# A change to a kernel

A Trainium2 kernel in Tile. Each change is traced through the code before it is run; then its result is given, and at the end why.

## The inputs

From the reference program:

~~~python
kernel_name = 'mk_adj_resnorm_d2_adj_64_6da680'
def setup_inputs(seed: int = 0):
    np.random.seed(seed)
    _w = jnp.asarray
    def _rec_inputs():
        import jax
        import jax.numpy as jnp
        _gk = jax.random.key(seed)
        x = -9.806e-05 + 1 * jax.random.normal(jax.random.fold_in(_gk, 1), (4096, 64), jnp.float32)
        _a = jax.random.bernoulli(jax.random.fold_in(_gk, 2), 0.00390625, (4096, 4096))
        _af = _a.astype(jnp.float32)
        adj = _af
        return x, adj
    x, adj = _rec_inputs()
    def _L0_gnn_setup():
        import jax, jax.numpy as jnp
        import numpy as np
        N, D_IN, D_OUT = (8192, 64, 64)
        MAX_NEIGH = 100
        DECAY = 0.5
        key = jax.random.key(seed)
        k1, k2, k3, k4 = jax.random.split(key, 4)
        stdv = 1.0 / np.sqrt(D_OUT)
        inputs = {'input': jax.random.normal(k1, (N, D_IN), dtype=jnp.float32), 'adj': jax.random.randint(k2, (N, N), 0, 2).astype(jnp.float32), 'weight': jax.random.uniform(k3, (D_IN, D_OUT), minval=-stdv, maxval=stdv, dtype=jnp.float32), 'bias': jax.random.uniform(k4, (D_OUT,), minval=-stdv, maxval=stdv, dtype=jnp.float32)}
        return inputs
    _L0_gnn_all = _L0_gnn_setup()
    _L0_gnn_in = {k: v for k, v in _L0_gnn_all.items() if k in ('weight', 'bias', )}
    del _L0_gnn_all
    def _L1_gnn_setup():
        import jax, jax.numpy as jnp
        import numpy as np
        N, D_IN, D_OUT = (16384, 64, 64)
        AVG_DEG = 32.0
        L2_EPS = 1e-12
        key = jax.random.key(seed)
        kx, ka, kw, kb = jax.random.split(key, 4)
        X = jax.random.normal(kx, (N, D_IN), dtype=jnp.float32)
        adj = (jax.random.uniform(ka, (N, N)) < AVG_DEG / N).astype(jnp.float32)
        bound = 1.0 / np.sqrt(2 * D_IN)
        W = jax.random.uniform(kw, (2 * D_IN, D_OUT), dtype=jnp.float32, minval=-bound, maxval=bound)
        b = jax.random.uniform(kb, (D_OUT,), dtype=jnp.float32, minval=-bound, maxval=bound)
        return {'X': X, 'adj': adj, 'W': W, 'b': b}
    _L1_gnn_all = _L1_gnn_setup()
    _L1_gnn_in = {k: v for k, v in _L1_gnn_all.items() if k in ('W', 'b', )}
    del _L1_gnn_all
    return {
        "x": x,
        "adj": adj,
        "L0_gnn_weight": _L0_gnn_in["weight"],
        "L0_gnn_bias": _L0_gnn_in["bias"],
        "L1_gnn_W": _L1_gnn_in["W"],
        "L1_gnn_b": _L1_gnn_in["b"],
    }
~~~

## The kernel

This version passes the check below.

~~~python
from collections import defaultdict
from contextlib import ExitStack
import concourse.bass as bass
import concourse.tile as tile
from concourse import mybir
from concourse.bass import ts
from concourse._compat import with_exitstack
F32 = mybir.dt.float32
BF16 = mybir.dt.bfloat16
FP16 = mybir.dt.float16
F8 = mybir.dt.float8e4
I16 = mybir.dt.int16
I32 = mybir.dt.int32
AF = mybir.ActivationFunctionType
ALU = mybir.AluOpType
AX = mybir.AxisListType
PE = mybir.EngineType.PE
ACT = mybir.EngineType.Activation
DVE = mybir.EngineType.DVE
POOL = mybir.EngineType.Pool
SP = mybir.EngineType.SP
P = 128
R = 512
TB = R // P
KB = 4
H = P // 2
MAX_NEIGH = 100
STEP = 128.0
W_EXP = 127 - MAX_NEIGH
LO = 2048.0
LN_EPS = 1e-5
L2_EPS = 1e-12
QUOTA = 4
KEPT = 4
@with_exitstack
def adj_resnorm_kernel(
    ctx: ExitStack,
    tc: tile.TileContext,
    x: bass.AP,
    x_pairs: bass.AP,
    adjT: bass.AP,
    w0: bass.AP,
    b0: bass.AP,
    w1: bass.AP,
    b1: bass.AP,
    out: bass.AP,
):
    nc = tc.nc
    D = w0.shape[0]
    NG, NK = adjT.shape[0], adjT.shape[1]
    NB = NK * KB
    NH = 2 * NB
    NS = NG * NK
    PSUM = bass.MemoryType.PSUM
    const = ctx.enter_context(tc.tile_pool(name="const", bufs=1))
    a16p = ctx.enter_context(tc.tile_pool(name="a16", bufs=23))
    a8p = ctx.enter_context(tc.tile_pool(name="a8", bufs=KEPT * (NK - KEPT)))
    wp = ctx.enter_context(tc.tile_pool(name="wp", bufs=2))
    epi = ctx.enter_context(tc.tile_pool(name="epi", bufs=2))
    one = ctx.enter_context(tc.tile_pool(name="one", bufs=3))
    small = ctx.enter_context(tc.tile_pool(name="small", bufs=2))
    ps_v = ctx.enter_context(tc.tile_pool(name="ps_v", bufs=2, space=PSUM))
    ps_a = ctx.enter_context(tc.tile_pool(name="ps_a", bufs=1, space=PSUM))
    ps_m = ctx.enter_context(tc.tile_pool(name="ps_m", bufs=2, space=PSUM))
    ctx.enter_context(tc.manual_schedule(engines={PE, ACT, DVE, POOL, SP}))
    chunks = []
    for g in range(NG):
        n = 1 if g == 0 else 2 if g < 4 else 4
        chunks += [[(g, k) for k in range(k0, k0 - n, -1)] for k0 in range(NK - 1, -1, -n)]
    steps = [s for c in chunks for s in c]
    when = {s: i for i, s in enumerate(steps)}
    A = [[None] * NK for _ in range(NG)]
    loads = iter(steps)
    def load_next(n=1, pieces=1):
        for _ in range(n):
            s = next(loads, None)
            if s is None:
                return
            g, k = s
            a = a16p.tile([P, KB, R], BF16, tag="a16", name=f"a16_{g}_{k}")
            for h in range(pieces):
                qs = slice(h * KB // pieces, (h + 1) * KB // pieces)
                nc.gpsimd.dma_start(out=a[:, qs, :], in_=adjT[g, k][:, qs, :])
            A[g][k] = a
    x1 = const.tile([P, NB, D], F32, name="x1")
    xhl = const.tile([P, NB, 2 * D], FP16, name="xhl")
    x1hl = const.tile([P, NB, 2 * D], FP16, name="x1hl")
    c1 = const.tile([P, NB, D], F32, name="c1")
    xp = c1
    def load_xp(k):
        nc.gpsimd.dma_start(out=xp[:, ts(k, KB), :], in_=x_pairs[:, ts(k, KB), :])
    def load_x(g):
        nc.gpsimd.dma_start(out=x1[:, ts(g, TB), :], in_=x[:, ts(g, TB), :])
    load_next(1, pieces=2)
    dist = epi.tile([P, P], I32, tag="hT", name="dist")
    nc.gpsimd.iota(dist, [[1, P]], base=0, channel_multiplier=-1)
    of_p = epi.tile([P, P], I32, tag="y", name="of_p")
    nc.gpsimd.iota(of_p, [[2, KB], [2 * KB, 16], [1, 2]], base=0, channel_multiplier=-1)
    of_m = epi.tile([P, P], I32, tag="z", name="of_m")
    nc.gpsimd.iota(of_m, [[4, 2], [1, 2], [2 * KB, 16], [2, 2]], base=0, channel_multiplier=-1)
    for k in range(NK - 1, 0, -2):
        load_xp(k)
        load_xp(k - 1)
        load_next()
    idle = epi.tile([P, R], BF16, tag="near", name="idle")
    nc.vector.memset(idle, 0.0)
    PW = 2 * NK - 2
    pick = const.tile([P, PW + 32], BF16, name="pick")
    nc.vector.memset(pick, 0.0)
    nc.vector.memset(pick[0:H, PW : PW + 1], 1.0)
    nc.vector.memset(pick[H:P, PW + 1 : PW + 2], 1.0)
    ones = const.tile([P, 1], BF16, name="ones")
    nc.vector.memset(ones, 1.0)
    zero = const.tile([P, 1], F32, name="zero")
    nc.vector.memset(zero, 0.0)
    eps_ln = const.tile([P, 1], F32, name="eps_ln")
    nc.vector.memset(eps_ln, LN_EPS)
    tri = const.tile([P, H], BF16, name="tri")
    ident = const.tile([P, P], F32, name="ident")
    nc.vector.tensor_scalar(ident, dist, 0.0, None, ALU.is_equal)
    for c in range(2):
        rows = slice(c * H, (c + 1) * H)
        nc.vector.tensor_scalar(tri[rows], dist[rows, rows], 0.0, -STEP, ALU.is_lt, ALU.mult)
        nc.vector.scalar_tensor_tensor(
            tri[rows], ident[rows, rows], STEP * MAX_NEIGH, tri[rows], ALU.mult, ALU.add
        )
    mine = const.tile([P, 2 * NK, H], BF16, name="mine")
    for q in range(KB):
        rows = slice(q * 32, (q + 1) * 32)
        one_hot = ident[rows, q * 32 : q * 32 + 2 * NK].unsqueeze(2).to_broadcast([32, 2 * NK, H])
        if q % 2:
            nc.scalar.mul(mine[rows], one_hot, STEP)
        else:
            nc.vector.tensor_scalar(mine[rows], one_hot, STEP, None, ALU.mult)
    has = epi.tile([P, P], BF16, tag="sq", name="has")
    nc.vector.tensor_scalar(has, of_p, 0.0, None, ALU.is_equal)
    past = epi.tile([P, P], BF16, tag="hT", name="past")
    nc.vector.tensor_scalar(past, of_m, 0.0, None, ALU.is_lt)
    pf = ps_m.tile([P, P], F32, tag="m", name="pf")
    nc.tensor.matmul(pf, lhsT=has[0:NH, :], rhs=past[0:NH, :], start=True, stop=True)
    further = const.tile([P, P], BF16, name="further")
    nc.vector.tensor_copy(further, pf)
    most = const.tile([P, 1], F32, name="most")
    nc.vector.memset(most, MAX_NEIGH)
    less = const.tile([P, 1], F32, name="less")
    nc.vector.memset(less, -STEP * MAX_NEIGH)
    w0_sb = const.tile([P, D], F32, name="w0_sb")
    wn_sb = const.tile([P, D], F32, name="wn_sb")
    w1_sb = const.tile([D + 1, 2 * D], F32, name="w1_sb")
    b0_sb = const.tile([P, D], F32, name="b0_sb")
    part = {}
    deg = const.tile([P, NB], F32, name="deg")
    least = const.tile([P, NB], F32, name="least")
    x1T = const.tile([D + 1, R], F32, name="x1T")
    nc.vector.memset(x1T[D : D + 1, :], 1.0)
    def load_weights():
        nc.sync.dma_start(out=w0_sb[0:D, :], in_=w0)
        nc.sync.dma_start(out=w0_sb[D:P, :], in_=w0)
        nc.sync.dma_start(out=b0_sb, in_=b0.partition_broadcast(P))
        nc.sync.dma_start(out=w1_sb[0:D, 0:D], in_=w1[0:D, :])
        nc.sync.dma_start(out=w1_sb[0:D, D : 2 * D], in_=w1[D : 2 * D, :])
        nc.sync.dma_start(out=w1_sb[D : D + 1, 0:D], in_=b1[None, :])
        nc.sync.dma_start(out=wn_sb[0:D, :], in_=w1[D : 2 * D, :])
        nc.sync.dma_start(out=wn_sb[D:P, :], in_=w1[D : 2 * D, :])
    xrs = {}
    def split_x(k):
        bs = ts(k, KB)
        nc.scalar.copy(xhl[:, bs, 0:D], xp[:, bs, :])
        xrs[k] = epi.tile([P, KB, D], F32, tag="z", name=f"xr_{k}")
        nc.gpsimd.tensor_tensor(xrs[k], xp[:, bs, :], xhl[:, bs, 0:D], ALU.subtract)
    def split_x_low(k):
        nc.vector.tensor_scalar(xhl[:, ts(k, KB), D : 2 * D], xrs[k], LO, None, ALU.mult)
    def prepare():
        nc.vector.tensor_scalar(w0_sb[0:D, :], w0_sb[0:D, :], 2.0**W_EXP, None, ALU.mult)
        nc.vector.tensor_scalar(w0_sb[D:P, :], w0_sb[D:P, :], 2.0**W_EXP / LO, None, ALU.mult)
        nc.vector.memset(w1_sb[D : D + 1, D : 2 * D], 0.0)
    def prepare_last():
        nc.vector.tensor_scalar(wn_sb[D:P, :], wn_sb[D:P, :], 1.0 / LO, None, ALU.mult)
    def add_b0(g):
        xs = x1[:, ts(g, TB), :]
        nc.gpsimd.tensor_tensor(xs, xs, b0_sb.unsqueeze(1).to_broadcast([P, TB, D]), ALU.add)
    cnt = {}
    cs = {}
    near = {}
    def count(g, k, first, last):
        if first:
            cnt[g] = ps_m.tile([P, R], F32, tag="m", name=f"cnt_{g}_{k}")
        for q in range(KB):
            nc.tensor.matmul(
                cnt[g][q * 32 : (q + 1) * 32, :],
                lhsT=pick[:, PW - 2 * k : PW - 2 * k + 32],
                rhs=A[g][k][:, q, :],
                start=first,
                stop=last,
            )
        if last:
            new = one.tile([P, R], BF16, tag="cs", name=f"cs_{g}_{k}")
            if g in cs:
                nc.vector.tensor_tensor(new, cnt[g], cs[g], ALU.add)
            else:
                nc.vector.tensor_copy(new, cnt[g])
            cs[g] = new
    def spread(g, k):
        pr = ps_m.tile([P, R], F32, tag="m", name=f"rep_{g}_{k}")
        nc.tensor.matmul(pr, lhsT=further, rhs=cs[g], start=True, stop=True)
        near[g] = epi.tile([P, R], BF16, tag="near", name=f"near_{g}_{k}")
        nc.scalar.activation(near[g], pr, AF.Relu, bias=most, scale=-1.0)
    halves = [slice(0, H), slice(H, P)]
    def weigh(g, k, nr):
        w = wp.tile([P, KB, R], I16, tag="w", name=f"w_{g}_{k}")
        v = [ps_v.tile([P, 2, R], F32, tag="v", name=f"v_{g}_{k}_{i}") for i in range(2)]
        for i in range(2):
            for r in range(2):
                for c in range(2):
                    nc.tensor.matmul(
                        v[i][halves[c], r, :],
                        lhsT=tri[halves[r], :],
                        rhs=A[g][k][halves[r], 2 * i + c, :],
                        start=True,
                        stop=False,
                    )
        for i in range(2):
            for r in range(2):
                rows = slice((2 * i + r) * 32, (2 * i + r + 1) * 32)
                nc.tensor.matmul(
                    v[i][:, r, :],
                    lhsT=mine[rows, 2 * k : 2 * k + 2, :],
                    rhs=nr[rows, :],
                    start=False,
                    stop=True,
                )
        nc.scalar.activation(w[:, 0:2, :], v[0], AF.Relu, bias=less)
        nc.vector.tensor_scalar(w[:, 2:4, :], v[1], -STEP * MAX_NEIGH, 0.0, ALU.add, ALU.max)
        return w
    acc0 = {}
    def gather(g, k, w):
        if k == NK - 1:
            acc0[g] = ps_a.tile([P, R], F32, tag="acc0", name=f"acc0_{g}")
        for q in range(KB):
            b = k * KB + q
            nc.tensor.matmul(
                acc0[g],
                lhsT=xhl[:, b, :],
                rhs=w[:, q, :].bitcast(BF16),
                start=(k, q) == (NK - 1, 0),
                stop=(k, q) == (0, KB - 1),
            )
    def second(acc, g, b, first, last):
        nc.tensor.matmul(acc, lhsT=x1hl[:, b, :], rhs=A[g][b // KB][:, b % KB, :], start=first, stop=last)
    to_keep = [(g, k, h) for g in range(KEPT) for k in range(NK - 1, KEPT - 1, -1) for h in range(2)]
    kept = {}
    def keep_next():
        if not to_keep:
            return
        g, k, h = to_keep.pop(0)
        if h == 0:
            kept[g, k] = a8p.tile([P, KB, R], F8, tag="a8", name=f"a8_{g}_{k}")
        qs = slice(h * KB // 2, (h + 1) * KB // 2)
        nc.scalar.copy(kept[g, k][:, qs, :], A[g][k][:, qs, :], saturate=False)
        if h == 1:
            A[g][k] = kept[g, k]
    jobs = [(0, 0, 2), (1, 0, 2), (2, 0, 2), (3, 0, 3), (2, 2, 4), (0, 2, 4), (1, 2, 4)]
    jobs += [(g, 0, g) for g in range(4, NG - 1)]
    have = {g: 0 for g in range(NG)}
    acc1 = {}
    todo = [(g, b, b == k0 * KB, b == k1 * KB - 1) for g, k0, k1 in jobs for b in range(k0 * KB, k1 * KB)]
    def ready(i, g, b):
        k = b // KB
        return i >= NK * (k + 1) + 7 and i >= when[g, k]
    def evict_part(g):
        acc = acc1.pop(g)
        if g in part:
            nc.vector.tensor_tensor(part[g], acc, part[g], ALU.add)
        else:
            part[g] = const.tile([P, R], F32, name=f"part_{g}")
            nc.vector.tensor_copy(part[g], acc)
    def some_sums(i, n):
        done = None
        while n and todo and done is None and ready(i, todo[0][0], todo[0][1]):
            g, b, first, last = todo.pop(0)
            if first:
                acc1[g] = ps_a.tile([P, R], F32, tag="acc1", name=f"acc_part_{g}_{b}")
            second(acc1[g], g, b, first, last)
            have[g] = b // KB + 1
            n -= 1
            if last:
                done = g
        return done
    ep = {}
    def root_a(v, eps, name):
        s = small.tile([P, v.shape[1]], F32, tag="s", name=f"s_{name}")
        nc.scalar.activation(s, v, AF.Sqrt, bias=eps)
        return s
    def root_b(s, v, eps, name):
        q = small.tile([P, v.shape[1]], F32, tag="q", name=f"q_{name}")
        nc.vector.tensor_tensor(q, s, s, ALU.mult)
        nc.vector.scalar_tensor_tensor(q, q, eps, v, ALU.add, ALU.add)
        r = small.tile([P, v.shape[1]], F32, tag="r", name=f"r_{name}")
        nc.vector.reciprocal(q, q)
        nc.vector.scalar_tensor_tensor(r, s, 2.0, q, ALU.mult, ALU.mult)
        return r
    def moments(y, name):
        n = y.shape[1]
        st = small.tile([P, n, 6], F32, tag="st", name=f"st_{name}")
        mv = small.tile([P, n, 2], F32, tag="mv", name=f"mv_{name}")
        for t in range(n):
            nc.vector.bn_stats(st[:, t, :], y[:, t, :])
        for t in range(n):
            nc.vector.bn_aggr(mv[:, t, :], st[:, t, :])
        return mv
    def first_hT(g):
        ep["hT", g] = epi.tile([P, R], F32, tag="hT", name=f"hT0_{g}")
        nc.scalar.copy(ep["hT", g], acc0[g])
    def first_pz(g):
        pz = ep["pz", g] = ps_m.tile([P, TB, D + 1], F32, tag="m", name=f"pz0_{g}")
        for t in range(TB):
            nc.tensor.matmul(pz[:, t, 0:D], lhsT=ep["hT", g][:, ts(t, P)], rhs=w0_sb, start=True, stop=True)
        for t in range(TB):
            nc.tensor.matmul(pz[:, t, D : D + 1], lhsT=cs[g][:, ts(t, P)], rhs=ones, start=True, stop=True)
    def first_y(g):
        pz = ep["pz", g]
        y = ep["y", g] = epi.tile([P, TB, D], F32, tag="y", name=f"y0_{g}")
        nc.vector.tensor_tensor(y, pz[:, :, 0:D], x1[:, ts(g, TB), :], ALU.add)
        nc.vector.tensor_scalar(deg[:, ts(g, TB)], pz[:, :, D], 1.0, 1.0, ALU.add, ALU.max)
    def first_mv(g):
        ep["mv", g] = moments(ep["y", g], f"l0_{g}")
    def first_least(g):
        m = least[:, ts(g, TB)]
        nc.vector.tensor_scalar(m, deg[:, ts(g, TB)], L2_EPS, None, ALU.mult)
        nc.vector.tensor_tensor(m, m, m, ALU.mult)
    def first_s(g):
        ep["s", g] = root_a(ep["mv", g][:, :, 1], eps_ln, f"l0_{g}")
    def first_r(g):
        ep["r", g] = root_b(ep["s", g], ep["mv", g][:, :, 1], eps_ln, f"l0_{g}")
    def first_x1(g):
        mv, y, r = ep["mv", g], ep["y", g], ep["r", g]
        for t in range(TB):
            nc.vector.tensor_scalar(
                x1[:, g * TB + t, :], y[:, t, :], mv[:, t, 0:1], r[:, t : t + 1], ALU.subtract, ALU.mult
            )
    def first_hi(g):
        nc.scalar.copy(x1hl[:, ts(g, TB), 0:D], x1[:, ts(g, TB), :])
    def first_xl(g):
        xl = ep["xl", g] = epi.tile([P, TB, D], F32, tag="z", name=f"xl_{g}")
        nc.vector.tensor_tensor(xl, x1[:, ts(g, TB), :], x1hl[:, ts(g, TB), 0:D], ALU.subtract)
    def first_lo(g):
        nc.scalar.mul(x1hl[:, ts(g, TB), D : 2 * D], ep["xl", g], LO)
    def first_px(g):
        px = ep["px", g] = ps_m.tile([D, R], F32, tag="m", name=f"px_{g}")
        for t in range(TB):
            nc.tensor.transpose(px[:, ts(t, P)], x1[:, g * TB + t, :], ident)
    def first_x1T(g):
        nc.scalar.copy(x1T[0:D, :], ep["px", g])
    def first_pu(g):
        pu = ep["pu", g] = ps_m.tile([P, TB, 2 * D], F32, tag="m", name=f"pu_{g}")
        for t in range(TB):
            nc.tensor.matmul(pu[:, t, :], lhsT=x1T[:, ts(t, P)], rhs=w1_sb, start=True, stop=True)
    def first_c1(g):
        pu = ep["pu", g]
        t1 = epi.tile([P, TB, D], F32, tag="sq", name=f"t1_{g}")
        nc.vector.tensor_tensor(t1, pu[:, :, 0:D], deg[:, ts(g, TB)].unsqueeze(2).to_broadcast([P, TB, D]), ALU.mult)
        nc.vector.tensor_tensor(c1[:, ts(g, TB), :], pu[:, :, D : 2 * D], t1, ALU.add)
    hooks = defaultdict(list)
    def at(i, engine, fn, *args):
        hooks[i, engine].append((fn, args))
    def run(i, engine):
        for fn, args in hooks.pop((i, engine), []):
            fn(*args)
    for k in range(NK):
        i = when[0, k]
        at(i, POOL, split_x, k)
        at(i, DVE, split_x_low, k)
    at(NK - 2, DVE, prepare)
    at(2 * NK + 2, DVE, prepare_last)
    for g in range(NG):
        at(g, POOL, load_x, g)
        at(NK + g, POOL, add_b0, g)
    for g in range(NG - 1):
        i = NK * (g + 1)
        at(i + 1, ACT, first_hT, g)
        at(i + 1, PE, first_pz, g)
        at(i + 2, DVE, first_y, g)
        at(i + 3, DVE, first_mv, g)
        at(i + 4, ACT, first_s, g)
        at(i + 4, DVE, first_r, g)
        at(i + 5, DVE, first_x1, g)
        at(i + 5, DVE, first_least, g)
        at(i + 6, ACT, first_hi, g)
        at(i + 6, DVE, first_xl, g)
        at(i + 6, PE, first_px, g)
        at(i + 7, ACT, first_lo, g)
        at(i + 7, ACT, first_x1T, g)
        at(i + 7, PE, first_pu, g)
        at(i + 8, DVE, first_c1, g)
    pi = ps_m.tile([P, R], F32, tag="m", name="pi")
    for i in range(12):
        nc.tensor.matmul(pi, lhsT=idle[:, 0:P], rhs=idle, start=True, stop=True)
    count(0, NK - 1, True, True)
    nc.vector.memset(w0_sb, 0.0)
    load_weights()
    spread(0, NK - 1)
    held = None
    for c, chunk in enumerate(chunks):
        ahead = chunks[c + 1] if c + 1 < len(chunks) else []
        n, m = len(chunk), len(ahead)
        shares = [ahead[i * m // n : (i + 1) * m // n] for i in range(n)]
        for i in range(0, n - 1, 2):
            shares[i : i + 2] = [shares[i] + shares[i + 1], []]
        nr = near[chunk[0][0]]
        for (g, k), share in zip(chunk, shares):
            i = when[g, k]
            run(i, ACT)
            run(i, POOL)
            load_next()
            for s in share:
                count(*s, s == ahead[0], s == ahead[-1])
            w = weigh(g, k, nr)
            done = some_sums(i, QUOTA)
            if share and share[-1] == ahead[-1]:
                spread(*ahead[-1])
            if i >= NK:
                keep_next()
            if held is not None:
                gather(*held)
            held = (g, k, w)
            run(i, PE)
            run(i, DVE)
            if done is not None:
                evict_part(done)
    assert not todo
    L = NG - 1
    acc = {}
    def own(g, k0, k1):
        for b in range(k0 * KB, k1 * KB):
            second(acc[g], g, b, b == have[g] * KB, b == NB - 1)
    def last_hT(g):
        ep["hT", g] = epi.tile([P, R], F32, tag="hT", name=f"hT1_{g}")
        if g in part:
            nc.vector.tensor_tensor(ep["hT", g], acc[g], part[g], ALU.add)
        else:
            nc.scalar.copy(ep["hT", g], acc[g])
    def blocks(u):
        return slice(u[0] * TB, (u[-1] + 1) * TB)
    def last_pz(u):
        pz = ep["pz1", u] = ps_m.tile([P, len(u) * TB, D], F32, tag="m", name=f"pz1_{u[0]}")
        for t in range(len(u) * TB):
            h = ep["hT", u[t // TB]]
            nc.tensor.matmul(pz[:, t, :], lhsT=h[:, ts(t % TB, P)], rhs=wn_sb, start=True, stop=True)
    def last_z(u):
        n = len(u) * TB
        z = ep["z", u] = epi.tile([P, n, D], F32, tag="z", name=f"z_{u[0]}")
        nc.vector.tensor_tensor(z, ep["pz1", u], c1[:, blocks(u), :], ALU.add)
        nc.scalar.activation(z, z, AF.Relu)
        sq = ep["sq", u] = epi.tile([P, n, D], F32, tag="sq", name=f"sq_{u[0]}")
        nc.scalar.activation(sq, z, AF.Square)
    def last_ss(u):
        ss = ep["ss", u] = small.tile([P, len(u) * TB], F32, tag="ss", name=f"ss_{u[0]}")
        nc.vector.tensor_reduce(ss, ep["sq", u], AX.X, ALU.add)
        nc.vector.tensor_tensor(ss, ss, least[:, blocks(u)], ALU.max)
        ep["sn", u] = root_a(ss, zero, f"n_{u[0]}")
    def last_y(u, engine):
        n = len(u) * TB
        rn = root_b(ep["sn", u], ep["ss", u], zero, f"n_{u[0]}")
        y = ep["y1", u] = epi.tile([P, n, D], F32, tag="y", name=f"y1_{u[0]}")
        nc.vector.tensor_tensor(y, ep["z", u], rn.unsqueeze(2).to_broadcast([P, n, D]), ALU.mult)
        for h, g in enumerate(u):
            ys = y[:, ts(h, TB), :]
            engine.tensor_tensor(ys, ys, x1[:, ts(g, TB), :], ALU.add)
    def last_mv(u):
        ep["mv1", u] = moments(ep["y1", u], f"l1_{u[0]}")
        ep["s1", u] = root_a(ep["mv1", u][:, :, 1], eps_ln, f"l1_{u[0]}")
    def last_off(u):
        n = len(u) * TB
        mv = ep["mv1", u]
        r = ep["r1", u] = root_b(ep["s1", u], mv[:, :, 1], eps_ln, f"l1_{u[0]}")
        off = ep["off", u] = small.tile([P, n], F32, tag="off", name=f"off_{u[0]}")
        nc.vector.scalar_tensor_tensor(off, mv[:, :, 0], -1.0, r, ALU.mult, ALU.mult)
        ep["o", u] = wp.tile([P, n, D], F32, tag="w", name=f"o_{u[0]}")
    def last_o(u, t0, t1, on_dve=False):
        y, mv, r, off, o = (ep[n, u] for n in ("y1", "mv1", "r1", "off", "o"))
        for t in range(t0, t1):
            if on_dve:
                nc.vector.tensor_scalar(
                    o[:, t, :], y[:, t, :], mv[:, t, 0:1], r[:, t : t + 1], ALU.subtract, ALU.mult
                )
            else:
                nc.scalar.activation(
                    o[:, t, :], y[:, t, :], AF.Identity, bias=off[:, t : t + 1], scale=r[:, t : t + 1]
                )
    def store(u):
        for h, g in enumerate(u):
            nc.sync.dma_start(out=out[g], in_=ep["o", u][:, ts(h, TB), :])
    gather(*held)
    run(NS, DVE)
    first_hT(L)
    va = ps_v.tile([P, 2, R], F32, tag="v", name="va")
    vb = ps_v.tile([P, 2, R], F32, tag="v", name="vb")
    acc.update({0: va[:, 0, :], 1: vb[:, 0, :], 4: va[:, 1, :], 5: vb[:, 1, :]})
    for g, tag in ((2, "acc0"), (3, "acc1")):
        acc[g] = ps_a.tile([P, R], F32, tag=tag, name=f"acc_right_{g}")
    own(0, have[0], have[0] + 1)
    first_pz(L)
    first_y(L)
    first_mv(L)
    first_s(L)
    first_r(L)
    first_x1(L)
    first_hi(L)
    first_xl(L)
    first_lo(L)
    first_least(L)
    own(0, have[0] + 1, L)
    own(1, have[1], L)
    first_px(L)
    first_x1T(L)
    own(0, L, NG)
    last_hT(0)
    own(1, L, NG)
    last_hT(1)
    first_pu(L)
    first_c1(L)
    units = [(0, 1), (2, 3), (4, 5), (6,), (7,)]
    for i, u in enumerate(units):
        prev = units[i - 1] if 0 < i < len(units) - 1 else None
        new = units[i + 1] if i + 1 < len(units) else ()
        for g in new:
            if g > 5:
                acc[g] = ps_a.tile([P, R], F32, tag=f"acc{g % 2}", name=f"acc_right_{g}")
        mid = min(have[new[0]] + 2, NG) if new and i else None
        if mid:
            own(new[0], have[new[0]], mid)
        last_pz(u)
        for g in new:
            own(g, mid if mid and g == new[0] else have[g], NG)
        last_z(u)
        if prev:
            last_off(prev)
            last_o(prev, 0, 2)
        last_ss(u)
        last_y(u, nc.gpsimd if len(u) > 1 else nc.vector)
        if prev:
            last_o(prev, 2, len(prev) * TB)
            store(prev)
        if new == units[-1]:
            last_mv(u)
            last_off(u)
            last_o(u, 0, TB)
            store(u)
            last_hT(L)
            continue
        if new:
            last_hT(new[0])
        last_mv(u)
        for g in new[1:]:
            last_hT(g)
    u = units[-1]
    last_off(u)
    last_o(u, 0, TB // 2)
    last_o(u, TB // 2, TB, on_dve=True)
    store(u)
_INS = ["x", "x_pairs", "adjT", "L0_gnn_weight", "L0_gnn_bias", "L1_gnn_W", "L1_gnn_b"]
def kernel(**inputs):
    import numpy as np
    import concourse.bacc as bacc
    from concourse.bass_utils import run_bass_kernel_spmd
    n, d = inputs["x"].shape
    arrays = dict(inputs)
    a = np.asarray(arrays.pop("adj")).reshape(n // R, R, n // (KB * P), KB, P)
    arrays["adjT"] = a.transpose(0, 2, 4, 3, 1)
    v = np.asarray(inputs["x"])
    arrays["x"] = v.reshape(n // P, P, d).transpose(1, 0, 2)
    v = v.reshape(n // (2 * P), 2, 2, P // 2, d)
    arrays["x_pairs"] = v.transpose(1, 3, 0, 2, 4).reshape(P, n // P, d)
    nc = bacc.Bacc("TRN2", target_bir_lowering=False, num_devices=1)
    sent, args = {}, []
    for name in _INS:
        v = np.ascontiguousarray(arrays[name])
        sent[f"in_{name}_dram"] = v
        args.append(nc.dram_tensor(f"in_{name}_dram", v.shape, mybir.dt.from_np(v.dtype), kind="ExternalInput").ap())
    args.append(nc.dram_tensor("out_0_dram", (n // R, P, TB, d), F32, kind="ExternalOutput").ap())
    with tile.TileContext(nc) as tc:
        adj_resnorm_kernel(tc, *args)
    r = run_bass_kernel_spmd(nc, [sent], core_ids=[0])
    o = r.results[0]["out_0_dram"]
    return np.ascontiguousarray(o.transpose(0, 2, 1, 3)).reshape(n, d)
~~~

## The check

Each version is built for the chip and then run in the instruction-level simulator with its race detector on. The run must end, and the outputs must be finite and agree with the reference within bounds. A version can fail by a data race, a semaphore race, a deadlock, NaN or inf, wrong values, a read of memory that it has not written, or a refusal by the build. The simulator fills memory that was never written with NaN and refuses most reads of bytes that still belong to an earlier tile. Tile gives a tile its slot at its first write; tiles of one tag take their slots in the order in which the code first writes them, while other ready work may be reordered; a deadlock over slots is found when the kernel is built.

## Change 1, to the kernel above

~~~diff
--- before.py
+++ after.py
@@ -94,14 +94,15 @@
     load_next(1, pieces=2)
     dist = epi.tile([P, P], I32, tag="hT", name="dist")
     nc.gpsimd.iota(dist, [[1, P]], base=0, channel_multiplier=-1)
+    load_next()
     of_p = epi.tile([P, P], I32, tag="y", name="of_p")
     nc.gpsimd.iota(of_p, [[2, KB], [2 * KB, 16], [1, 2]], base=0, channel_multiplier=-1)
     of_m = epi.tile([P, P], I32, tag="z", name="of_m")
     nc.gpsimd.iota(of_m, [[4, 2], [1, 2], [2 * KB, 16], [2, 2]], base=0, channel_multiplier=-1)
-    for k in range(NK - 1, 0, -2):
+    load_xp(NK - 1)
+    for k in range(NK - 2, 2, -1):
+        load_next()
         load_xp(k)
-        load_xp(k - 1)
-        load_next()
     idle = epi.tile([P, R], BF16, tag="near", name="idle")
     nc.vector.memset(idle, 0.0)
     PW = 2 * NK - 2
@@ -115,15 +116,12 @@
     nc.vector.memset(zero, 0.0)
     eps_ln = const.tile([P, 1], F32, name="eps_ln")
     nc.vector.memset(eps_ln, LN_EPS)
-    tri = const.tile([P, H], BF16, name="tri")
     ident = const.tile([P, P], F32, name="ident")
     nc.vector.tensor_scalar(ident, dist, 0.0, None, ALU.is_equal)
-    for c in range(2):
-        rows = slice(c * H, (c + 1) * H)
-        nc.vector.tensor_scalar(tri[rows], dist[rows, rows], 0.0, -STEP, ALU.is_lt, ALU.mult)
-        nc.vector.scalar_tensor_tensor(
-            tri[rows], ident[rows, rows], STEP * MAX_NEIGH, tri[rows], ALU.mult, ALU.add
-        )
+    has = epi.tile([P, P], BF16, tag="sq", name="has")
+    nc.vector.tensor_scalar(has, of_p, 0.0, None, ALU.is_equal)
+    past = epi.tile([P, P], BF16, tag="hT", name="past")
+    nc.vector.tensor_scalar(past, of_m, 0.0, None, ALU.is_lt)
     mine = const.tile([P, 2 * NK, H], BF16, name="mine")
     for q in range(KB):
         rows = slice(q * 32, (q + 1) * 32)
@@ -132,14 +130,13 @@
             nc.scalar.mul(mine[rows], one_hot, STEP)
         else:
             nc.vector.tensor_scalar(mine[rows], one_hot, STEP, None, ALU.mult)
-    has = epi.tile([P, P], BF16, tag="sq", name="has")
-    nc.vector.tensor_scalar(has, of_p, 0.0, None, ALU.is_equal)
-    past = epi.tile([P, P], BF16, tag="hT", name="past")
-    nc.vector.tensor_scalar(past, of_m, 0.0, None, ALU.is_lt)
-    pf = ps_m.tile([P, P], F32, tag="m", name="pf")
-    nc.tensor.matmul(pf, lhsT=has[0:NH, :], rhs=past[0:NH, :], start=True, stop=True)
-    further = const.tile([P, P], BF16, name="further")
-    nc.vector.tensor_copy(further, pf)
+    tri = const.tile([P, H], BF16, name="tri")
+    for c in range(2):
+        rows = slice(c * H, (c + 1) * H)
+        nc.vector.tensor_scalar(tri[rows], dist[rows, rows], 0.0, -STEP, ALU.is_lt, ALU.mult)
+        nc.vector.scalar_tensor_tensor(
+            tri[rows], ident[rows, rows], STEP * MAX_NEIGH, tri[rows], ALU.mult, ALU.add
+        )
     most = const.tile([P, 1], F32, name="most")
     nc.vector.memset(most, MAX_NEIGH)
     less = const.tile([P, 1], F32, name="less")
@@ -260,7 +257,7 @@
         if h == 1:
             A[g][k] = kept[g, k]
     jobs = [(0, 0, 2), (1, 0, 2), (2, 0, 2), (3, 0, 3), (2, 2, 4), (0, 2, 4), (1, 2, 4)]
-    jobs += [(g, 0, g) for g in range(4, NG - 1)]
+    jobs += [(4, 0, 4), (5, 0, 5), (6, 0, 3)]
     have = {g: 0 for g in range(NG)}
     acc1 = {}
     todo = [(g, b, b == k0 * KB, b == k1 * KB - 1) for g, k0, k1 in jobs for b in range(k0 * KB, k1 * KB)]
@@ -373,8 +370,8 @@
     at(NK - 2, DVE, prepare)
     at(2 * NK + 2, DVE, prepare_last)
     for g in range(NG):
-        at(g, POOL, load_x, g)
-        at(NK + g, POOL, add_b0, g)
+        at(NK * g + 3, POOL, load_x, g)
+        at(NK * g + 7, POOL, add_b0, g)
     for g in range(NG - 1):
         i = NK * (g + 1)
         at(i + 1, ACT, first_hT, g)
@@ -395,6 +392,10 @@
     pi = ps_m.tile([P, R], F32, tag="m", name="pi")
     for i in range(12):
         nc.tensor.matmul(pi, lhsT=idle[:, 0:P], rhs=idle, start=True, stop=True)
+    pf = ps_m.tile([P, P], F32, tag="m", name="pf")
+    nc.tensor.matmul(pf, lhsT=has[0:NH, :], rhs=past[0:NH, :], start=True, stop=True)
+    further = const.tile([P, P], BF16, name="further")
+    nc.vector.tensor_copy(further, pf)
     count(0, NK - 1, True, True)
     nc.vector.memset(w0_sb, 0.0)
     load_weights()
@@ -412,9 +413,12 @@
             run(i, ACT)
             run(i, POOL)
             load_next()
+            if i < 3:
+                load_xp(2 - i)
+            w = weigh(g, k, nr) if i == 0 else None
             for s in share:
                 count(*s, s == ahead[0], s == ahead[-1])
-            w = weigh(g, k, nr)
+            w = w or weigh(g, k, nr)
             done = some_sums(i, QUOTA)
             if share and share[-1] == ahead[-1]:
                 spread(*ahead[-1])
@@ -430,75 +434,115 @@
     assert not todo
     L = NG - 1
     acc = {}
-    def own(g, k0, k1):
-        for b in range(k0 * KB, k1 * KB):
+    a_half, b_half = slice(0, R // 2), slice(R // 2, R)
+    def own(g, b0, b1):
+        for b in range(b0, b1):
             second(acc[g], g, b, b == have[g] * KB, b == NB - 1)
+    def own_half(rows, b0, b1):
+        for b in range(b0, b1):
+            nc.tensor.matmul(
+                acc[L, rows.start],
+                lhsT=x1hl[:, b, :],
+                rhs=A[L][b // KB][:, b % KB, rows],
+                start=b == 0,
+                stop=b == NB - 1,
+            )
     def last_hT(g):
         ep["hT", g] = epi.tile([P, R], F32, tag="hT", name=f"hT1_{g}")
         if g in part:
             nc.vector.tensor_tensor(ep["hT", g], acc[g], part[g], ALU.add)
         else:
             nc.scalar.copy(ep["hT", g], acc[g])
-    def blocks(u):
-        return slice(u[0] * TB, (u[-1] + 1) * TB)
+    def half_hT(rows):
+        if rows.start == 0:
+            ep["hT", L] = epi.tile([P, R], F32, tag="hT", name=f"hT1_{L}")
+        nc.scalar.copy(ep["hT", L][:, rows], acc[L, rows.start])
+    def unit(*slabs):
+        return "_".join(map(str, slabs)), [g * TB + t for g in slabs for t in range(TB)]
+    def half_unit(h):
+        return f"{L}{'ab'[h]}", [L * TB + 2 * h, L * TB + 2 * h + 1]
+    def spans(bs):
+        for t in range(0, len(bs), TB):
+            n = min(TB, len(bs) - t)
+            yield slice(t, t + n), slice(bs[t], bs[t] + n)
     def last_pz(u):
-        pz = ep["pz1", u] = ps_m.tile([P, len(u) * TB, D], F32, tag="m", name=f"pz1_{u[0]}")
-        for t in range(len(u) * TB):
-            h = ep["hT", u[t // TB]]
-            nc.tensor.matmul(pz[:, t, :], lhsT=h[:, ts(t % TB, P)], rhs=wn_sb, start=True, stop=True)
+        name, bs = u
+        pz = ep["pz1", name] = ps_m.tile([P, len(bs), D], F32, tag="m", name=f"pz1_{name}")
+        for t, b in enumerate(bs):
+            h = ep["hT", b // TB]
+            nc.tensor.matmul(pz[:, t, :], lhsT=h[:, ts(b % TB, P)], rhs=wn_sb, start=True, stop=True)
     def last_z(u):
-        n = len(u) * TB
-        z = ep["z", u] = epi.tile([P, n, D], F32, tag="z", name=f"z_{u[0]}")
-        nc.vector.tensor_tensor(z, ep["pz1", u], c1[:, blocks(u), :], ALU.add)
-        nc.scalar.activation(z, z, AF.Relu)
-        sq = ep["sq", u] = epi.tile([P, n, D], F32, tag="sq", name=f"sq_{u[0]}")
-        nc.scalar.activation(sq, z, AF.Square)
+        name, bs = u
+        z = ep["z", name] = epi.tile([P, len(bs), D], F32, tag="z", name=f"z_{name}")
+        for t, c in spans(bs):
+            nc.vector.tensor_tensor(z[:, t, :], ep["pz1", name][:, t, :], c1[:, c, :], ALU.add)
+    def last_sq(u, on_act):
+        name, bs = u
+        z = ep["z", name]
+        sq = ep["sq", name] = epi.tile([P, len(bs), D], F32, tag="sq", name=f"sq_{name}")
+        if on_act:
+            nc.scalar.activation(sq, z, AF.Relu)
+            nc.scalar.activation(sq, sq, AF.Square)
+        else:
+            nc.vector.scalar_tensor_tensor(sq, z, 0.0, z, ALU.max, ALU.mult)
     def last_ss(u):
-        ss = ep["ss", u] = small.tile([P, len(u) * TB], F32, tag="ss", name=f"ss_{u[0]}")
-        nc.vector.tensor_reduce(ss, ep["sq", u], AX.X, ALU.add)
-        nc.vector.tensor_tensor(ss, ss, least[:, blocks(u)], ALU.max)
-        ep["sn", u] = root_a(ss, zero, f"n_{u[0]}")
-    def last_y(u, engine):
-        n = len(u) * TB
-        rn = root_b(ep["sn", u], ep["ss", u], zero, f"n_{u[0]}")
-        y = ep["y1", u] = epi.tile([P, n, D], F32, tag="y", name=f"y1_{u[0]}")
-        nc.vector.tensor_tensor(y, ep["z", u], rn.unsqueeze(2).to_broadcast([P, n, D]), ALU.mult)
-        for h, g in enumerate(u):
-            ys = y[:, ts(h, TB), :]
-            engine.tensor_tensor(ys, ys, x1[:, ts(g, TB), :], ALU.add)
+        name, bs = u
+        ss = ep["ss", name] = small.tile([P, len(bs)], F32, tag="ss", name=f"ss_{name}")
+        nc.vector.tensor_reduce(ss, ep["sq", name], AX.X, ALU.add)
+        for t, c in spans(bs):
+            nc.vector.tensor_tensor(ss[:, t], ss[:, t], least[:, c], ALU.max)
+        ep["sn", name] = root_a(ss, zero, f"n_{name}")
+    def last_rn(u):
+        name, bs = u
+        ep["rn", name] = root_b(ep["sn", name], ep["ss", name], zero, f"n_{name}")
+    def last_y(u, on_pool):
+        name, bs = u
+        n = len(bs)
+        y = ep["y1", name] = epi.tile([P, n, D], F32, tag="y", name=f"y1_{name}")
+        rn = ep["rn", name].unsqueeze(2).to_broadcast([P, n, D])
+        nc.vector.scalar_tensor_tensor(y, ep["z", name], 0.0, rn, ALU.max, ALU.mult)
+        engine = nc.gpsimd if on_pool else nc.vector
+        for t, c in spans(bs):
+            engine.tensor_tensor(y[:, t, :], y[:, t, :], x1[:, c, :], ALU.add)
     def last_mv(u):
-        ep["mv1", u] = moments(ep["y1", u], f"l1_{u[0]}")
-        ep["s1", u] = root_a(ep["mv1", u][:, :, 1], eps_ln, f"l1_{u[0]}")
-    def last_off(u):
-        n = len(u) * TB
-        mv = ep["mv1", u]
-        r = ep["r1", u] = root_b(ep["s1", u], mv[:, :, 1], eps_ln, f"l1_{u[0]}")
-        off = ep["off", u] = small.tile([P, n], F32, tag="off", name=f"off_{u[0]}")
-        nc.vector.scalar_tensor_tensor(off, mv[:, :, 0], -1.0, r, ALU.mult, ALU.mult)
-        ep["o", u] = wp.tile([P, n, D], F32, tag="w", name=f"o_{u[0]}")
-    def last_o(u, t0, t1, on_dve=False):
-        y, mv, r, off, o = (ep[n, u] for n in ("y1", "mv1", "r1", "off", "o"))
-        for t in range(t0, t1):
-            if on_dve:
+        name, bs = u
+        mv = ep["mv1", name] = moments(ep["y1", name], f"l1_{name}")
+        ep["s1", name] = root_a(mv[:, :, 1], eps_ln, f"l1_{name}")
+    def last_r(u, on_act):
+        name, bs = u
+        mv = ep["mv1", name]
+        r = ep["r1", name] = root_b(ep["s1", name], mv[:, :, 1], eps_ln, f"l1_{name}")
+        if on_act:
+            off = ep["off", name] = small.tile([P, len(bs)], F32, tag="off", name=f"off_{name}")
+            nc.vector.scalar_tensor_tensor(off, mv[:, :, 0], -1.0, r, ALU.mult, ALU.mult)
+    def last_o(u, on_act):
+        name, bs = u
+        y, mv, r = ep["y1", name], ep["mv1", name], ep["r1", name]
+        o = wp.tile([P, len(bs), D], F32, tag="w", name=f"o_{name}")
+        for t in range(len(bs)):
+            if on_act:
+                off = ep["off", name]
+                nc.scalar.activation(
+                    o[:, t, :], y[:, t, :], AF.Identity, bias=off[:, t : t + 1], scale=r[:, t : t + 1]
+                )
+            else:
                 nc.vector.tensor_scalar(
                     o[:, t, :], y[:, t, :], mv[:, t, 0:1], r[:, t : t + 1], ALU.subtract, ALU.mult
                 )
-            else:
-                nc.scalar.activation(
-                    o[:, t, :], y[:, t, :], AF.Identity, bias=off[:, t : t + 1], scale=r[:, t : t + 1]
-                )
-    def store(u):
-        for h, g in enumerate(u):
-            nc.sync.dma_start(out=out[g], in_=ep["o", u][:, ts(h, TB), :])
+        for t, c in spans(bs):
+            g, c0 = divmod(c.start, TB)
+            nc.sync.dma_start(out=out[g][:, c0 : c0 + c.stop - c.start, :], in_=o[:, t, :])
     gather(*held)
     run(NS, DVE)
     first_hT(L)
     va = ps_v.tile([P, 2, R], F32, tag="v", name="va")
     vb = ps_v.tile([P, 2, R], F32, tag="v", name="vb")
-    acc.update({0: va[:, 0, :], 1: vb[:, 0, :], 4: va[:, 1, :], 5: vb[:, 1, :]})
-    for g, tag in ((2, "acc0"), (3, "acc1")):
-        acc[g] = ps_a.tile([P, R], F32, tag=tag, name=f"acc_right_{g}")
-    own(0, have[0], have[0] + 1)
+    def acc_of(g, tag, rows=R, name=None):
+        return ps_a.tile([P, rows], F32, tag=tag, name=f"acc_right_{name or g}")
+    acc.update({5: va[:, 0, :], 2: vb[:, 0, :], 1: va[:, 1, :], 4: vb[:, 1, :]})
+    acc[0] = acc_of(0, "acc1")
+    last = L * KB
+    own(5, 20, 24)
     first_pz(L)
     first_y(L)
     first_mv(L)
@@ -509,55 +553,98 @@
     first_xl(L)
     first_lo(L)
     first_least(L)
-    own(0, have[0] + 1, L)
-    own(1, have[1], L)
+    own(5, 24, last)
+    own(2, 16, last)
     first_px(L)
     first_x1T(L)
-    own(0, L, NG)
-    last_hT(0)
-    own(1, L, NG)
-    last_hT(1)
+    own(0, 16, 24)
+    own(5, last, NB)
+    last_hT(5)
+    own(2, last, NB)
+    last_hT(2)
     first_pu(L)
     first_c1(L)
-    units = [(0, 1), (2, 3), (4, 5), (6,), (7,)]
-    for i, u in enumerate(units):
-        prev = units[i - 1] if 0 < i < len(units) - 1 else None
-        new = units[i + 1] if i + 1 < len(units) else ()
-        for g in new:
-            if g > 5:
-                acc[g] = ps_a.tile([P, R], F32, tag=f"acc{g % 2}", name=f"acc_right_{g}")
-        mid = min(have[new[0]] + 2, NG) if new and i else None
-        if mid:
-            own(new[0], have[new[0]], mid)
-        last_pz(u)
-        for g in new:
-            own(g, mid if mid and g == new[0] else have[g], NG)
-        last_z(u)
-        if prev:
-            last_off(prev)
-            last_o(prev, 0, 2)
-        last_ss(u)
-        last_y(u, nc.gpsimd if len(u) > 1 else nc.vector)
-        if prev:
-            last_o(prev, 2, len(prev) * TB)
-            store(prev)
-        if new == units[-1]:
-            last_mv(u)
-            last_off(u)
-            last_o(u, 0, TB)
-            store(u)
-            last_hT(L)
-            continue
-        if new:
-            last_hT(new[0])
-        last_mv(u)
-        for g in new[1:]:
-            last_hT(g)
-    u = units[-1]
-    last_off(u)
-    last_o(u, 0, TB // 2)
-    last_o(u, TB // 2, TB, on_dve=True)
-    store(u)
+    u = unit(5, 2)
+    last_pz(u)
+    own(0, 24, NB)
+    last_z(u)
+    last_sq(u, True)
+    last_hT(0)
+    last_ss(u)
+    own(1, 16, NB)
+    last_rn(u)
+    last_hT(1)
+    last_y(u, True)
+    own(4, 16, 24)
+    v = unit(0, 1)
+    last_pz(v)
+    own(4, 24, NB)
+    last_z(v)
+    last_sq(v, True)
+    last_mv(u)
+    last_ss(v)
+    last_hT(4)
+    last_r(u, True)
+    last_o(u, True)
+    acc[3] = acc_of(3, "acc0")
+    own(3, 12, NB)
+    last_rn(v)
+    last_y(v, True)
+    last_hT(3)
+    acc[6] = acc_of(6, "acc1")
+    own(6, 12, 20)
+    u = unit(4, 3)
+    last_pz(u)
+    last_mv(v)
+    last_z(u)
+    last_sq(u, True)
+    last_r(v, True)
+    last_ss(u)
+    last_o(v, True)
+    own(6, 20, NB)
+    last_rn(u)
+    last_y(u, True)
+    last_hT(6)
+    acc[L, 0] = acc_of(L, "acc0", R // 2, "7a")
+    own_half(a_half, 0, NB // 2)
+    last_mv(u)
+    v = unit(6)
+    last_pz(v)
+    own_half(a_half, NB // 2, NB)
+    last_r(u, True)
+    last_z(v)
+    last_sq(v, False)
+    last_ss(v)
+    half_hT(a_half)
+    last_o(u, True)
+    last_rn(v)
+    last_y(v, True)
+    acc[L, R // 2] = acc_of(L, "acc1", R // 2, "7b")
+    own_half(b_half, 0, NB // 2)
+    u, w = half_unit(0), half_unit(1)
+    last_pz(u)
+    own_half(b_half, NB // 2, NB)
+    last_z(u)
+    last_sq(u, False)
+    last_ss(u)
+    last_mv(v)
+    last_rn(u)
+    last_y(u, False)
+    half_hT(b_half)
+    last_pz(w)
+    last_r(v, True)
+    last_o(v, True)
+    last_z(w)
+    last_sq(w, False)
+    last_ss(w)
+    last_mv(u)
+    last_rn(w)
+    last_y(w, False)
+    last_r(u, True)
+    last_o(u, True)
+    last_mv(w)
+    last_r(w, False)
+    last_o(w, False)
 _INS = ["x", "x_pairs", "adjT", "L0_gnn_weight", "L0_gnn_bias", "L1_gnn_W", "L1_gnn_b"]
 def kernel(**inputs):
     import numpy as np
~~~

### Trace

1. The hunks in order.
 - Preamble loads: one extra `load_next()` after `dist`, then `load_xp(NK - 1)` and a loop k = NK-2..3 alternating `load_next()` and `load_xp(k)`. Touches a16 and `xp` (= `c1`).
 - `has`, `past` (tags sq, hT) move ahead of `mine`; `tri` moves after it; `pf` (tag m) moves after `pi`.
 - `jobs`: g = 6 now ends at k = 3 instead of 6.
 - Hooks: `load_x` at 8g+3, `add_b0` at 8g+7.
 - Main loop: `load_xp(2 - i)` for i < 3; at i = 0 `weigh` precedes the counts.
 - Tail: `own` takes block numbers, slab 7 is split into halves, units are renamed, ReLU is folded into the square and into y, and the stage order is written out.

2. Sizes: n = 4096, R = 512, so NG = 8, NK = 8, NB = 32, TB = 4, NS = 64, and `when[g,k]` = 8g+7-k. Are all eight `xp` groups written before use? The preamble loads k = 7, then 6, 5, 4, 3; steps 0, 1, 2 load 2, 1, 0. `split_x(k)` runs at step 7-k: k=3 at 4, k=2 at 5, k=1 at 6, k=0 at 7. Every load is emitted first, and the first `c1` overwrite, `first_c1(0)`, is at step 16.

3. a16 has 23 slots. The preamble now loads 1+1+4 = 6 tiles, so step s loads tile s+6 (formerly s+5). Could Pool block on a slot whose release needs a later Pool load? That load requires at least s+7-23 = s-16 releases.
 Kept tiles release at steps 9, 11, ..., 39. `some_sums` takes one tile per step: (0,0)@15, (0,1)@23, (1,0)..(2,1)@24-27, (3,0)..(3,2)@31-33, (2,2)@34, (2,3)@39, (0,2)..(1,3)@40-43, (4,0..3)@44-47, (5,0..4)@48-52, (6,0..2)@55-57.
 - s = 22: need 6, have 7+1 = 8.
 - s = 30: need 14, have 11+6 = 17.
 - s = 38: need 22, have 15+10 = 25.
 - s = 54: need 38, have 16+24 = 40.
 - s = 57, tile 63: need 41, have 43.
 PE at step s needs at most tile s+5 (step 30 counts tiles 32..35), which is emitted by step s-1. No cycle forms. At the end 21 tiles remain live: (3,3), four of g4, three of g5, five of g6, eight of g7.

4. Preamble moves. Tag hT holds `dist` and `past`, two slots, and `dist` is still live for `tri`; the next hT user is step 9. `of_m` (z) is read by `past` before the z slots are needed a second time. Tag m order is now pi, pf, cnt_0_7, rep_0_7. cnt needs pi released, which only the PE writes earlier in the queue; rep needs pf released by the copy into `further`, emitted earlier and not dependent on rep. `further` is written before `spread` reads it.

5. Step 0: `near[0]` comes from `spread(0, NK - 1)` before the loop, so the early `weigh` has its operand. `w = w or weigh(...)` keeps the tile at i = 0, provided a tile object is truthy; no printed line shows otherwise.

6. Moved x loads: `load_x(g)` at 8g+3, `add_b0(g)` at 8g+7, `first_y(g)` at 8g+10. For g = 7 these are 59, 63 and after the loop, all emitted. `b0_sb` is loaded before the loop. `first_x1(g-1)` touches another slab.

7. Start flags of `own`: it starts at `have[g] * KB`: g0,1,2,4 at 16, g5 at 20, g3 at 12, g6 at 12. The first calls are own(5,20), own(2,16), own(0,16), own(1,16), own(4,16), own(3,12), own(6,12). Each run then continues to 32 with no gap: 5 goes 20-24-28-32, 2 goes 16-28-32, 6 goes 12-20-32. Every g in 0..6 has a `part`. Slab 7 uses `own_half`, 0-16-32, in both halves.

8. PSUM: 4+2+2 = 8 banks. Does a new group clear another's bits? The Trainium skill's PSUM page says `first_mm` clears the entire 2 KiB bank on the written quadrants. 5 and 1 sit in va banks 0 and 1, 2 and 4 in vb banks 0 and 1. Slab 0 uses acc1 after the last eviction at step 57; slab 3 uses acc0 after `first_hT(L)`; 6 takes acc1 after `last_hT(0)`; 7a takes acc0 after `last_hT(3)`; 7b takes acc1 after `last_hT(6)`. Each half tile is [P,256] with a bank to itself. Separate banks also keep the evacuations away from running matmuls.

9. Tail slots, two per tag, in code order.
 - hT: 5, 2; pz(5,2) precedes 0, 1; pz(0,1) precedes 4, 3; pz(4,3) precedes 6; hT7 is one tile, filled in halves. pz(7a) reads columns 0..255 only, already written by `half_hT(a_half)`.
 - y: y52 is freed by o(52) before y01; y01 by o(01) before y43; y43 by o(43) before y6; y6 and y7a are both live; o(6) precedes y7b.
 - s: at ss(7a), n6 and l1_43 are spent; l1_6 and n7a fill both slots; r(6) and rn(7a) precede n7b; r(7a) precedes l1_7b.
 - r: rn43 follows y(01) and o(01); r1_6 follows y(7a); rn7b takes a slot with r1_6 already spent by o(6).
 - z, sq, ss, mv, off: every third tile is written after the first one's last reader; for mv, r(6) precedes mv(7b).
 - w: the o tiles wait only on stores on SP, which wait on earlier outputs.

10. Arithmetic: `sq` is max(z,0)*z, which is relu squared; y is max(z,0)*rn. The ACT variant writes Relu into sq before squaring. z is left unrectified, but both readers rectify. `pz1` is the sole PSUM input of its add. Pool's y+x1 has only SBUF operands, as the GPSIMD rule demands.

11. Indices: spans of unit(5,2) give rows 0:4 with blocks 20:24, then 4:8 with 8:12; half units give 0:2 with 28:30 and 30:32. The stores map to out[7] columns 0:2 and 2:4. pz for block 30 uses `ts(2, P)`, the second half. Whole units store out[5], out[2] and so on; all 32 blocks are stored once. `off` exists wherever `last_o` uses ACT; 7b uses neither.

12. No fault was found. The riskiest new access is the a16 load one tile earlier with fewer early sums; the tightest count is two releases to spare at step 54, closed by (6,0..2) leaving at 55-57 and the 16 kept copies. Next is reuse of acc1 by slab 6, closed by `last_hT(0)` ahead of `acc[6]`. The forecast is a pass, with a small remainder for builder behaviour such as truthiness of the tile.

Verdict before the run: it passes the check (chance of passing: 90 in 100).

### Result

The version passed the check.

## Why change 1 passed

A near version deadlocked:

~~~text
DeadlockException: Deadlock detected!
Tile a16_7_0_2492 (needed by I-2493, InstDMACopy from kernel.py::83) is waiting for a slot of tag 'a16' of pool 'a16' (bufs=23); all of that tag's slots are held by a16_3_3_1059, a16_4_4_1371, a16_4_5_1325, a16_4_6_1283, a16_4_7_1234, a16_5_5_1661, a16_5_6_1625, a16_5_7_1577, a16_6_0_2185, a16_6_1_2143, a16_6_2_2109, a16_6_3_2058, a16_6_4_2024, a16_6_5_1981, a16_6_6_1941, a16_6_7_1895, a16_7_1_2455, a16_7_2_2427, a16_7_3_2380, a16_7_4_2350, a16_7_5_2306, a16_7_6_2267, a16_7_7_2222.
If the tiles on a line above must be live at the same time, raise bufs= for their tag or give some of them another tag.
[cut]
~~~

From that version to this one:

~~~diff
--- before.py
+++ after.py
@@ -258,5 +258,5 @@
             A[g][k] = kept[g, k]
     jobs = [(0, 0, 2), (1, 0, 2), (2, 0, 2), (3, 0, 3), (2, 2, 4), (0, 2, 4), (1, 2, 4)]
-    jobs += [(g, 0, g) for g in range(4, NG - 2)]
+    jobs += [(4, 0, 4), (5, 0, 5), (6, 0, 3)]
     have = {g: 0 for g in range(NG)}
     acc1 = {}
@@ -593,5 +593,5 @@
     last_hT(3)
     acc[6] = acc_of(6, "acc1")
-    own(6, 0, 8)
+    own(6, 12, 20)
     u = unit(4, 3)
     last_pz(u)
@@ -602,5 +602,5 @@
     last_ss(u)
     last_o(v, True)
-    own(6, 8, NB)
+    own(6, 20, NB)
     last_rn(u)
     last_y(u, True)
~~~

The easiest place to break is tag `a16`: 64 adjacency tiles pass through `bufs=23`, so the load of `a16_7_0` needs 41 earlier tiles released. `keep_next` frees 16. The early sums free 4+4+4+3 tiles of slabs 0 to 3, 4 of slab 4, 5 of slab 5 and, by `(6, 0, 3)`, 3 of slab 6: 27 in all. That makes 43 releases, leaving 21 tiles for the tail.

The near version's `jobs += [(g, 0, g) for g in range(4, NG - 2)]` gives slab 6 no early sum. Only 40 releases exist, so 24 tiles would have to be live in 23 slots. Its message lists exactly those holders: one of slab 3, four of slab 4, three of slab 5, all eight of slab 6 and seven of slab 7, with `a16_7_0` waiting. Slab 6's last readers stood in the tail as `own(6, 0, 8)` and `own(6, 8, NB)`, behind main-loop work that needs `a16_7_0`. The line `jobs += [(4, 0, 4), (5, 0, 5), (6, 0, 3)]` moves three tiles' last reads to steps 55 to 57, and `own(6, 12, 20)` continues at `have[6] * KB` = 12. The rule on slots comes from the message and the stated Tile behaviour.

On a chip. No chip run of this version is shown, and a pass in the simulator leaves that open.

The trace in hindsight. The forecast was right; step 3 decided it. One statement is false, and two counts include releases written after the load in its step. Step 9: "the o tiles wait only on stores on SP". The first two o tiles take the `w` slots of the last two `weigh` tiles, so they wait on `gather` reading those; both gathers are written earlier. Step 3: "s = 57: need 41, have 43". The load precedes `some_sums` in its step; counting only releases written before it, 16 kept and 26 summed give 42. Step 12: "the tightest count is two releases to spare at step 54". Counting only releases written before the load, one is spare at step 23 (need 7, have 8) and at steps 55, 56 and 57 (39, 40, 41 against 40, 41, 42). The conclusion survives. Step 5's tile truthiness rested on no printed line; the pass shows it does no harm here, but not its value, since a second `weigh` might also give right results (not run).

To carry over. When a change alters how far loads run ahead or which partial sums run early, count for each load the releases of the tile tag that do not need that load or a later one, and compare the tiles left live with `bufs`.
